# A change to a kernel

A Trainium2 kernel in Tile. Each change is traced through the code before it is run; then its result is given, and at the end why.

## The inputs

From the reference program:

~~~python
kernel_name = 'mk_gnn_resnorm_d1_gnn_r8_5393a1'
~~~

The reference program's inputs, by name, type and shape:

~~~text
x: float32 [6250, 128]
src: int32 [206250]
dst: int32 [206250]
edge_attr_32: float32 [206250, 32]
edge_attr_32_n2: float32 [206250, 32]
edge_weight: float32 [206250]
L0_gnn_rad_W1: float32 [32, 128]
L0_gnn_rad_b1: float32 [128]
L0_gnn_rad_W2: float32 [128, 128]
L0_gnn_rad_b2: float32 [128]
L0_gnn_sph_W1: float32 [32, 128]
L0_gnn_sph_b1: float32 [128]
L0_gnn_sph_W2: float32 [128, 128]
L0_gnn_sph_b2: float32 [128]
L0_gnn_Wq: float32 [128, 128]
L0_gnn_Wk: float32 [128, 128]
L0_gnn_Wv: float32 [128, 128]
~~~

## The kernel

This version passes the check below. Parts that the changes do not touch are left out, as marked.

~~~python
import math
from contextlib import ExitStack
import numpy as np
import concourse.bass as bass
import concourse.tile as tile
from concourse import mybir
from concourse.bass import ds
from concourse.masks import make_identity
from concourse._compat import with_exitstack
F32 = mybir.dt.float32
BF16 = mybir.dt.bfloat16
U8 = mybir.dt.uint8
I32 = mybir.dt.int32
AF = mybir.ActivationFunctionType
OP = mybir.AluOpType
AX = mybir.AxisListType
PSUM = bass.MemoryType.PSUM
DRAM = bass.MemoryType.DRAM
SP = mybir.EngineType.SP
ACT = mybir.EngineType.Activation
WAIT = mybir.DependencyInfo(mybir.DependencyClass.Sync, mybir.DependencyReason.DATA)
P = 128
N = 6250
D = 128
HEADS = 8
HD = D // HEADS
R = 32
E = 206250
GT = 16
QT = 4
NQ = GT // QT
NG = math.ceil(E / (P * GT))
NT = NG * GT
EG = P * GT
EQ = P * QT
QUADS = math.ceil(E / EQ)
PAIRS = math.ceil(NG / 2)
NB = math.ceil(N / P)
NBC = 7
ROWS = (NB + 1) * P
W = 32
LB = 4
ROW_BYTES = 2 * D * 4
XQ = 8
SOON = 24
MSGS = 10
ACTS = 8
RING = 16
ROW_TILES = 60
ROW_FIRST = 8
ROW_LAST = 401
ROW_LEAD = 6
ROW_ACT = 68
ROW_LOAD = 6
ROW_CARRY = 2
ROW_UNITS = {SP: 32, ACT: 32}
XU = 4
WRITE_LAG = 3
READY_LAG = 2
MAGIC = float(0x5f3759df)
ROW_SEMS = 8
CHECK = 20
XL = 3
X_FREE = 2
X_OLD = 10
FEATS_OLD = 5
NEIGHBORS = 16.0
EPS = 1e-5
SCALE = 1.0 / (math.sqrt(HD) * NEIGHBORS)
@with_exitstack
def gnn_kernel(ctx, tc, x, src, dst, weight, edges, rad_W1, rad_b1, rad_W2, rad_b2,
               sph_W1, sph_b1, sph_W2, sph_b2, Wq, Wk, Wv, out):
    nc = tc.nc
    const = ctx.enter_context(tc.tile_pool(name="const", bufs=1))
    dram = ctx.enter_context(tc.tile_pool(name="dram", bufs=1, space=DRAM))
    kv_tab = dram.tile([NB * P, 2 * D], F32, name="kv_tab")
    rel_lin = dram.tile([2, PAIRS, GT, P], BF16, name="rel_lin")
    rel_pair = dram.tile([PAIRS, NQ, NQ, 2, EQ], BF16, name="rel_pair")
    acc = dram.tile([ROWS, D], F32, name="acc")
    wkv = const.tile([P, 2 * D], F32, name="wkv")
    wq = const.tile([P, D], F32, name="wq")
    dst_i = const.tile([P, NT], I32, name="dst_i")
    src_i = const.tile([P, NT], I32, name="src_i")
    src_x = const.tile([P, math.ceil(XQ / NQ) * GT], I32, name="src_x")
    src_s = const.tile([P, SOON * QT], I32, name="src_s")
    scale = const.tile([P, NT], F32, name="scale")
    w1 = const.tile([P, D], F32, name="w1")
    w2 = const.tile([P, 2, D], F32, name="w2")
    b1 = const.tile([P, 2], F32, name="b1")
    b2 = const.tile([P, 2], F32, name="b2")
    bsum = const.tile([P, 1], F32, name="bsum")
    brow = const.tile([P, QT, D], BF16, name="brow")
    onesb = const.tile([P, P], BF16, name="onesb")
    ident = const.tile([P, P], F32, name="ident")
    col = const.tile([P, P], F32, name="col")
    row = const.tile([P, 1], F32, name="row")
    roww = const.tile([P, 1], F32, name="roww")
    ones = const.tile([P, P], F32, name="ones")
    eps = const.tile([P, 1], F32, name="eps")
    rel = const.tile([P, NT], F32, name="rel")
    gb_i = const.tile([1, NG], I32, name="gb_i")
    off = const.tile([P, NG, NQ], F32, name="off")
    rowq = const.tile([P, NG], F32, name="rowq")
    rowp = const.tile([P, NG], F32, name="rowp")
    gb = const.tile([P, NG], F32, name="gb")
    step = const.tile([P, NG - 1], F32, name="step")
    ends = const.tile([P, 8], F32, name="ends")
    general = const.tile([1, 1], I32, name="general")
    gp = ctx.enter_context(tc.tile_pool(name="group", bufs=2))
    ep = ctx.enter_context(tc.tile_pool(name="edge", bufs=2))
    acts = [ep.tile([P, EQ], F32, name=f"act_{n}", bufs=1) for n in range(ACTS)]
    aux = ctx.enter_context(tc.tile_pool(name="aux", bufs=1, space=PSUM))
    side = aux.tile([P, QT * P], F32, name="side")
    colp, rowwp = side[:, :P], side[:, P:P + 1]
    alphas = side[:, 2 * P:2 * P + QT * HEADS].rearrange("p (t h) -> p t h", h=HEADS)
    def quad_of(name, bufs, width=D):
        return ep.tile([P, QT, width], F32, name=name, bufs=bufs)
    def gather(o, table, index):
        return nc.gpsimd.indirect_dma_start(
            out=o, out_offset=None, in_=table,
            in_offset=bass.IndirectOffsetOnAxis(ap=index, axis=0))
    order = [g * NQ + j for g in range(NG) for j in (0, 2, 1, 3) if g * NQ + j < QUADS]
    row_at = [ROW_FIRST + (n + 1) * (ROW_LAST - ROW_FIRST) // ROW_TILES for n in range(ROW_TILES)]
    row_quads = {order[i] for i in row_at}
    row_of = {}
    row_done = {}
# ... lines 127 to 131 left out
    row_sems = [tc.alloc_semaphore(f"rows_{n}") for n in range(ROW_SEMS)]
    row_count = [0] * ROW_SEMS
    kv_sems = [tc.alloc_semaphore(f"kv_{n}") for n in range(RING + 1)]
    kv_count = [0] * (RING + 1)
    kv_done = {}
    def next_rows(engine, n, loads=True):
        left = rows_left[engine]
        n = min(n, owed[engine])
        while n > 0 and left and (loads or left[0][0] == 1):
            cost, issue = left.pop(0)
            issue()
            n -= cost
            owed[engine] -= cost
    r_of = {}
    feats_of, relb_of, act_of, kv_of, hot_of, hotT_of, x_of, q_of, msg_of = ({} for _ in range(9))
    po_of, part_of, to_of, tot_of, xT_of, y0_of, kq_of, pick_of, pq_of, pw_of = ({} for _ in range(10))
    def gathers(q, mark=None):
        kv = quad_of("kv", RING, 2 * D)
        at = len(kv_done) % RING
        for t in range(QT - 1 if q in row_quads else QT):
# ... lines 152 to 159 left out
            if mark is not None:
                tc.add_manual_dep(o.ins, mark.ins.name, WAIT, reason="no gather ahead of TensorE")
        kv_of[q] = kv
        kv_done[q] = kv_sems[at], kv_count[at]
    def open_tile(k, at_i):
# ... lines 165 to 167 left out
        def rows_by(engine, name, a, b):
            regs = {}
            def load(e, m):
                regs.update(zip(range(e, e + m), nc.values_load_multi_w_load_instructions(
                    at_i[q % P:q % P + 1, q // P, e:e + m], engines=(name,), min_val=0,
                    max_val=(N - 1) * ROW_BYTES,
                    skip_runtime_bounds_check_because="senders are nodes")[1]))
            def row(p):
                o = engine.dma_start(row_of[q][p:p + 1, 0, :].bitcast(U8),
                                     table[:, ds(regs.pop(p), ROW_BYTES)])
                tc.no_tile_sem_insts.add(o.ins.name)
                tc.add_to_no_dep_group(f"rows_{q}", o.ins)
                o.then_inc(row_sems[k % ROW_SEMS], 16)
                row_count[k % ROW_SEMS] += 16
                row_done[q] = row_sems[k % ROW_SEMS], row_count[k % ROW_SEMS]
                row_issued[q] = row_issued.get(q, 0) + 1
# ... lines 184 to 188 left out
            rows_left[name] += items
            return sum(cost for cost, _ in items)
        n = P - ROW_ACT
        row_open.append({SP: rows_by(nc.sync, SP, 0, n), ACT: rows_by(nc.scalar, ACT, n, P)})
    def load_rows(i, at_i):
        tiles = min(max((i - ROW_FIRST + ROW_LEAD) * ROW_TILES / (ROW_LAST - ROW_FIRST), 0), ROW_TILES)
        while len(row_open) < math.ceil(tiles):
            open_tile(len(row_open), at_i)
        for engine in owed:
            due = sum(min(max(tiles - k, 0), 1) * work[engine] for k, work in enumerate(row_open))
            owed[engine] += math.ceil(due) - row_dealt[engine]
            row_dealt[engine] = math.ceil(due)
        next_rows(SP, owed[SP])
        next_rows(ACT, owed[ACT] - (ROW_CARRY if tiles < ROW_TILES else 0))
    def kv_parts(q, t):
        if q not in row_quads:
            return [(t, kv_of[q][:, t, :])]
        return [(slice(0, QT - 1), kv_of[q][:, :QT - 1, :]), (slice(QT - 1, QT), row_of[q])]
    def pair_of(u):
        return range(2 * u, min(2 * u + 2, NG))
    def load_feats(u, mark=None):
        pair = pair_of(u)
        feats = gp.tile([P, 2, EG // 2], F32, name="feats")
        for g in pair:
            feats_of[g] = feats[:, g - pair[0], :]
        o = nc.sync.dma_start(feats[:, :len(pair), :],
                              edges[pair[0]:pair[-1] + 1].rearrange("g p e -> p g e"))
        if mark is not None:
            tc.add_manual_dep(o.ins, mark.ins.name, WAIT, reason="one signal of TensorE a quad")
    def quads_in(g):
        return min(NQ, QUADS - g * NQ)
    def load_rel(u, pool, bufs):
        pair = pair_of(u)
        n = len(pair) * EQ
        relb = pool.tile([P, 2 * EQ], BF16, name="relb", bufs=bufs)
        for g in pair:
            relb_of[g] = relb[:, (g - pair[0]) * EQ:(g - pair[0] + 1) * EQ]
        r = rel_pair[u].rearrange("j n h e -> (j n) (h e)")[:, :n]
        nc.sync.dma_start(relb[:, :n], r[:, None, :].to_broadcast([NQ * NQ, W // NQ, n]))
    made = []
    def pick(g):
        n = quads_in(g)
        pick_of[g] = gp.tile([P, NQ, W], F32, name="pick")
        nc.vector.tensor_tensor(
            pick_of[g][:, :n, :], colp[:, None, :W].to_broadcast([P, n, W]),
            off[:, g, :n, None].to_broadcast([P, n, W]), op=OP.is_equal)
    def turn_q(g, pt):
        n = quads_in(g)
        o = nc.tensor.matmul(pt[:, :n * W], x_of[g], pick_of[g][:, :n, :], start=True, stop=True)
        for m in made:
            tc.declare_no_dep(o.ins, m.ins, reason="VectorE has read it")
        xT_of[g] = gp.tile([P, P], F32, name="xT")
        return lambda: nc.scalar.activation(xT_of[g][:, :n * W], pt[:, :n * W], AF.Copy)
    def make_q(g, pt):
        n = quads_in(g) * W
        nc.tensor.matmul(pt[:n, :D], xT_of[g][:, :n], wq, start=True, stop=True)
        q_of[g] = gp.tile([P, D], F32, name="q")
        return lambda: nc.scalar.activation(q_of[g][:n, :], pt[:n, :D], AF.Copy, scale=SCALE)
    def one_hots_T(g):
        hotT_of[g] = gp.tile([P, EQ], F32, name="hotT")
        nc.vector.tensor_tensor(hotT_of[g], relb_of[g], rowwp.to_broadcast([P, EQ]),
                                op=OP.is_equal)
    def one_hots(g):
        hot_of[g] = gp.tile([P, GT, W], F32, name="hot", bufs=3)
        nc.vector.tensor_tensor(
            hot_of[g], rel[:, g * GT:(g + 1) * GT, None].to_broadcast([P, GT, W]),
            colp[:, None, :W].to_broadcast([P, GT, W]), op=OP.is_equal)
    def rows_from(table, at):
        return table.bitcast(U8).rearrange("n b -> (n b)")[ds(at, P * D * 4)].rearrange(
            "(p b) -> p b", p=P)
    def load_x(g, mark=None):
        if g not in r_of:
            n = min(XU, NG - g)
            rows = nc.values_load_multi_w_load_instructions(
                gb_i[:1, g:g + n], engines=(SP,), min_val=0, max_val=(N - P) * D * 4,
                skip_runtime_bounds_check_because="the table is clamped to it")[1]
            r_of.update(zip(range(g, g + n), rows))
        x_of[g] = gp.tile([P, D], F32, name="x", bufs=XL + 4)
        o = nc.sync.dma_start(x_of[g].bitcast(U8), rows_from(x, r_of[g]))
        if mark is not None:
            tc.add_manual_dep(o.ins, mark.ins.name, WAIT, reason="one signal of TensorE a quad")
    manual = ctx.enter_context(ExitStack())
    manual.enter_context(tc.manual_schedule())
    nc.sync.dma_start(src_x, src[:, :math.ceil(XQ / NQ) * GT])
    nc.scalar.dma_start(wkv[:, :D], Wk)
    nc.scalar.dma_start(wkv[:, D:], Wv)
    nc.scalar.dma_start(wq, Wq)
    make_identity(nc, ident)
    nc.gpsimd.iota(col, pattern=[[1, P]], base=0, channel_multiplier=0,
                   allow_small_or_imprecise_dtypes=True)
    nc.gpsimd.iota(row, pattern=[[1, 1]], base=0, channel_multiplier=1,
                   allow_small_or_imprecise_dtypes=True)
    nc.vector.memset(ones, 1.0)
    nc.vector.memset(eps, EPS)
    lit = const.tile([P, 1], F32, name="lit")
# ... lines 284 to 286 left out
    with tc.tile_pool(name="nodes", bufs=1) as nodes, \
            tc.tile_pool(name="nodes_ps", bufs=2, space=PSUM) as nps:
        chunks = [(c, min(QT, NB - c)) for c in range(0, NB, QT)]
        quads_x = order[:XQ]
        xs_of, mark_of = {}, {}
        smalls = []
# ... lines 293 to 296 left out
        def load_nodes(k):
            c, n = chunks[k]
            xs = acts[k % ACTS].rearrange("p (t d) -> p t d", d=D)
            xs_of[k] = xs
            full = min(n, N // P - c)
            if full > 0:
                nc.sync.dma_start(xs[:, :full, :],
                                  x[c * P:(c + full) * P, :].rearrange("(p n) d -> p n d", p=P))
            if full < n:
                nc.vector.memset(xs[:, full, :], 0.0)
                nc.sync.dma_start(xs[:N - (c + full) * P, full, :], x[(c + full) * P:, :])
        def gather_x(q, mark=None):
            xs_of[q, "x"] = xs = quad_of("msg", MSGS)
            for t in range(QT):
                o = gather(xs[:, t, :], x, src_x[:, q * QT + t:q * QT + t + 1])
                if mark is not None:
                    tc.add_manual_dep(o.ins, mark.ins.name, WAIT, reason="TensorE is in time")
        def turn(k, n):
            pt = nps.tile([P, QT, P], F32, name="pt", bufs=3)
            for i in range(n):
                nc.tensor.transpose(pt[:, i, :], xs_of[k][:, i, :], ident)
            xT_of[k] = nodes.tile([P, QT, P], F32, name="xT", bufs=4)
            nc.scalar.activation(xT_of[k][:, :n, :], pt[:, :n, :], AF.Copy)
        def k_and_v(k, n):
            kvs = quad_of("kv", RING, 2 * D)
            for h in range(0, n, 2):
                m = min(2, n - h)
                pk = nps.tile([P, 2, 2 * D], F32, name="pk", bufs=3)
                for i in range(m):
                    mark_of[k] = nc.tensor.matmul(pk[:, i, :], xT_of[k][:, h + i, :], wkv,
                                                  start=True, stop=True)
                nc.vector.tensor_copy(kvs[:, h:h + m, :], pk[:, :m, :])
            return kvs
        def store(k, kvs):
            c, n = chunks[k]
            nc.sync.dma_start(kv_tab[c * P:(c + n) * P, :].rearrange("(p n) d -> p n d", p=P),
                              kvs[:, :n, :])
        qbs = []
        relT = nodes.tile([P, math.ceil(NT / P), P], BF16, name="relT")
        df = rel[:1, :NG * NQ]
        b_in = nodes.tile([P, 2, D], F32, name="b_in")
        b_left = nodes.tile([P, D], F32, name="b_left")
        b_part = nodes.tile([P, D], BF16, name="b_part")
        b_all = nodes.tile([P, D], F32, name="b_all")
        b_row = nodes.tile([P, 3], F32, name="b_row")
# ... lines 342 to 356 left out
        def firsts():
            nc.vector.tensor_copy(df, dst_i[:1, ::QT])
        def starts():
            pq = nps.tile([P, NG * NQ], F32, name="pb", bufs=1)
            nc.tensor.matmul(pq, ones[:1, :], df, start=True, stop=True)
            nc.vector.tensor_scalar(pq, pq, float(N - W), 0.0, op0=OP.min, op1=OP.max)
            qbs.append(pq.rearrange("p (g j) -> p g j", j=NQ))
        def receivers(part):
            g = slice(part * NG // 4, (part + 1) * NG // 4)
            t = slice(g.start * GT, g.stop * GT)
            relv, dstv = (v[:, t].rearrange("p (g j t) -> p g j t", j=NQ, t=QT) for v in (rel, dst_i))
            nc.vector.tensor_tensor(
                relv, dstv, qbs[0][:, g, :, None].to_broadcast([P, g.stop - g.start, NQ, QT]),
                op=OP.subtract)
# ... lines 371 to 384 left out
        def steps():
            nc.vector.tensor_tensor(step, gb[:, 1:], gb[:, :NG - 1], op=OP.subtract)
            nc.vector.tensor_scalar(rowp[:, 1:], step, -1.0, row, op0=OP.mult, op1=OP.add)
            nc.vector.memset(rowp[:, :1], -1.0)
        def turn_rel(t):
            n = min(P, NT - t)
            pt = nps.tile([P, QT, P], F32, name="pt", bufs=3)
            nc.tensor.transpose(pt[:n, 0, :], rel[:, t:t + n], ident)
            nc.scalar.activation(relT[:n, t // P, :], pt[:n, 0, :], AF.Copy)
# ... lines 394 to 409 left out
        def first_rel():
            turn_rel(0)
            store_rel(0, 1)
        AHEAD = RING - 2
# ... lines 414 to 416 left out
        def first_q(f):
            q0.append(nps.tile([P, NG * NQ], F32, name="pb", bufs=1)[:, :P])
            f(0, q0[-1])()
# ... lines 420 to 422 left out
        for part in range(1, 4):
# ... lines 424 to 427 left out
        warm = nps.tile([P, NG * NQ], F32, name="pb", bufs=1)
# ... lines 429 to 472 left out
    with tc.tile_pool(name="ps", bufs=1, space=PSUM) as pp, tc.tile_pool(name="loop", bufs=1) as lp:
        turns = [pp.tile([P, EQ], F32, name=f"pq_{n}") for n in range(2)]
        def next_bank():
            turns.append(turns.pop(0))
            return turns[-1]
        def hidden_of(q, i):
            g, j = divmod(q, NQ)
            r0, c0 = 2 * R * (j // 2) + i * R, EQ * (j % 2)
            act_of[q, i] = pp.tile([P, EQ], F32, name="ph", bufs=2)
            return nc.tensor.matmul(act_of[q, i], w1[r0:r0 + R, :],
                                    feats_of[g][r0:r0 + R, c0:c0 + EQ], start=True, stop=True)
        def biases(q):
            f = (q % NQ ^ 1) * W
            pw = pp.tile([P, EQ], F32, name="pw", bufs=2)
            nc.tensor.matmul(pw, onesb[f:f + 3, :], brow[f:f + 3].rearrange("p t d -> p (t d)"),
                             start=True, stop=False)
            pw_of[q] = pw.rearrange("p (t d) -> p t d", d=D)
        def q_at_edges(q):
            g, j = divmod(q, NQ)
            b = slice(j * W, (j + 1) * W)
            pq_of[q] = next_bank().rearrange("p (t d) -> p t d", d=D)
            made.clear()
            for t in range(QT):
                if t == QT // 2:
                    biases(q)
                o = nc.tensor.matmul(pq_of[q][:, t, :], hotT_of[g][b, t * P:(t + 1) * P],
                                     q_of[g][b, :], start=True, stop=True)
                made.append(o)
            return o
        def after(o, mark, reason="one signal of TensorE a quad"):
            tc.add_manual_dep(o.ins, mark.ins.name, WAIT, reason=reason)
        def first_layers(q):
            return [hidden_of(q, i) for i in range(2)][-1]
        silu_by = []
        def silus(q, mark, between=None):
            for i in range(2):
                act = acts[len(silu_by) % ACTS]
                o = nc.scalar.activation(act, act_of[q, i], AF.Silu, bias=b1[:, i:i + 1])
                if len(silu_by) >= ACTS:
                    tc.declare_no_dep(o.ins, silu_by[-ACTS].ins, reason="TensorE has read it")
                silu_by.append(o)
                if i == 0:
                    after(o, mark)
                act_of[q, i] = act
                if i == 0 and between:
                    between()
        def weigh(q):
            pw = pw_of[q]
            for t in range(QT):
                for i in range(2):
                    o = nc.tensor.matmul(pw[:, t, :], act_of[q, i][:, t * P:(t + 1) * P], w2[:, i, :],
                                         start=False, stop=(t == QT - 1 and i == 1))
            return o
        def multiply(q, mark=None, t=slice(0, QT)):
            if t.start == 0:
                kq_of[q] = quad_of("kq", 3)
            assert q not in row_issued or row_issued[q] == P
            waits = [(f"{name}_{q}", done[q]) for name, done in (("rows", row_done), ("kv", kv_done))
                     if t.start == 0 and q in done]
            if q == order[-1] and t.stop == QT:
                waits.append(("kv_last", (kv_sems[RING], kv_count[RING])))
            for group, done in waits:
                o = nc.vector.wait_ge(*done)
                tc.declare_fence(o.ins, group=group)
            for u, kv in kv_parts(q, t):
                o = nc.vector.tensor_tensor(kq_of[q][:, u, :], pq_of[q][:, u, :], kv[:, :, :D],
                                            op=OP.mult)
                if mark is not None:
                    after(o, mark)
        def scores(q, t=slice(0, QT), weighted=True):
            n = t.stop - t.start
            m = kq_of[q][:, t, :]
            nc.vector.tensor_tensor(m, pw_of[q][:, t, :], m, op=OP.mult)
            alpha = alphas[:, t, :]
            nc.vector.tensor_reduce(alpha, m.rearrange("p t (h e) -> p t h e", e=HD), AX.X, OP.add)
            if not weighted:
                return alpha
            nc.vector.tensor_tensor(
                alpha, alpha,
                scale[:, q * QT + t.start:q * QT + t.stop, None].to_broadcast([P, n, HEADS]),
                op=OP.mult)
            return alpha
        def messages(q, alpha, t=slice(0, QT)):
            if t.start == 0:
                msg_of[q] = quad_of("msg", MSGS)
            for u, kv in kv_parts(q, t):
                n = u.stop - u.start
                nc.vector.tensor_tensor(
                    msg_of[q][:, u, :].rearrange("p t (h e) -> p t h e", e=HD),
                    kv[:, :, D:].rearrange("p t (h e) -> p t h e", e=HD),
                    alpha[:, u.start - t.start:u.stop - t.start, :, None].to_broadcast(
                        [P, n, HEADS, HD]), op=OP.mult)
        def sum_quads(g, t, j=None):
            if g not in po_of:
                po_of[g] = pp.tile([P, D], F32, name="po")
            for j in range(NQ) if j is None else (j,):
                o = nc.tensor.matmul(po_of[g][j * W:(j + 1) * W, :], hot_of[g][:, j * QT + t, :],
                                     msg_of[g * NQ + j][:, t, :], start=(t == 0), stop=(t == QT - 1))
            return o
        def wide_one_hots(q):
            t = slice(q * QT, (q + 1) * QT)
            d = gp.tile([P, QT], F32, name="d", bufs=NQ)
            nc.vector.tensor_copy(d, dst_i[:, t])
            nc.vector.tensor_scalar(d, d, gb[:, q // NQ:q // NQ + 1], None, op0=OP.subtract)
            hot_of[q, "wide"] = lp.tile([P, QT, P], F32, name="hots", bufs=3)
            nc.vector.tensor_tensor(hot_of[q, "wide"], d[:, :, None].to_broadcast([P, QT, P]),
                                    colp[:, None, :].to_broadcast([P, QT, P]), op=OP.is_equal)
        def weigh_wide(q):
            for t in range(QT):
                hot = hot_of[q, "wide"][:, t, :]
                nc.scalar.activation(hot, hot, AF.Identity, scale=scale[:, q * QT + t:q * QT + t + 1],
                                     bias=ends[:, 7:8])
        def sum_wide(q, t, start=False, stop=False):
            nc.tensor.matmul(po_of[q // NQ], hot_of[q, "wide"][:, t, :], msg_of[q][:, t, :],
                             start=start, stop=stop)
        def place(g):
            to = to_of[g] = gp.tile([P, 2, P], F32, name="to" if g < NG - 2 else f"to_{NG - g}",
                                    bufs=2 if g < NG - 2 else 1)
            if g < NG - 1:
                nc.vector.tensor_scalar(to[:, 0, :], colp, rowq[:, g:g + 1], None, op0=OP.is_equal)
            nc.vector.tensor_scalar(to[:, 1, :], colp, rowp[:, g:g + 1], None, op0=OP.is_equal)
        def part_sums(g):
            n = quads_in(g) * W
            part_of[g] = gp.tile([P, D], F32, name="part")
            nc.scalar.activation(part_of[g][:n, :], po_of[g][:n, :], AF.Copy)
        def sum_group(g, bank=None, whole=False):
            n, part, to = quads_in(g) * W, part_of[g], to_of[g]
            ph = pp.tile([P, EQ], F32, name=bank, bufs=2) if bank else next_bank()
            nc.tensor.matmul(ph[:, :D], to[:n, 0, :], part[:n, :], start=True, stop=(g == 0))
            if g:
                nc.tensor.matmul(ph[:, :D], to[:, 1, :], tot_of[g - 1], start=False, stop=True)
            tot_of[g] = gp.tile([P, D], F32, name="tot")
            copy = lambda: nc.scalar.activation(tot_of[g], ph[:, :D], AF.Copy)
            return (copy, ph) if whole else copy
        def first_of(g):
            return max(g - (g - (NG - LB)) % LB, 0)
        def y0(g):
            return y0_of[first_of(g)][0][:, g - first_of(g), :]
        def moments(g, total, added=None):
            first = first_of(g)
            if g == first:
                y0_of[g] = (lp.tile([P, LB, D], F32, name="y0", bufs=3), gp.tile([P, LB, 2], F32, name="mv"))
            y, mv = y0_of[first]
            k = g - first
            if added is None:
                nc.vector.tensor_tensor(y[:, k, :], total, x_of[g], op=OP.add)
            st = gp.tile([P, 6], F32, name="st")
            nc.vector.bn_stats(st, y[:, k, :] if added is None else added)
            nc.vector.bn_aggr(mv[:, k, :], st)
        def shifts(a, b, rs):
            first, n = first_of(a), b - a
            shift = gp.tile([P, LB], F32, name="shift")
            nc.vector.scalar_tensor_tensor(shift[:, :n], y0_of[first][1][:, a - first:b - first, 0],
                                           -1.0, rs[:, :n], op0=OP.mult, op1=OP.mult)
            return shift
        def scaled(g, rs, shift, slot, total=None):
            y = y0_of[first_of(g)][0][:, g - first_of(g), :]
            nc.scalar.activation(y, y if total is None else total, AF.Identity, scale=rs, bias=shift)
            written.append((g, y, slot))
        root_steps = []
        def inverse_roots(a, b):
            n = b - a
            v, rs, h = (gp.tile([P, LB], F32, name=name) for name in ("v", "rs", "h"))
            v, r, h = v[:, :n], rs[:, :n], h[:, :n]
            def begin(i):
                nc.vector.tensor_scalar(v, y0_of[a][1][:, :n, 1], EPS, None, op0=OP.add)
                nc.vector.tensor_scalar(r.bitcast(I32), v.bitcast(I32), -0.5, MAGIC, op0=OP.mult, op1=OP.add)
            def newton(i):
                nc.vector.tensor_tensor(h, r, r, op=OP.mult)
                nc.vector.scalar_tensor_tensor(h, h, -0.5, v, op0=OP.mult, op1=OP.mult)
                nc.vector.scalar_tensor_tensor(r, h, 1.5, r, op0=OP.add, op1=OP.mult)
            def end(i):
                newton(i)
                shift = shifts(a, b, rs)
                for g in range(a, b):
                    ready.append((g, rs[:, g - a:g - a + 1], shift[:, g - a:g - a + 1]))
                ready_at.append(min(i + READY_LAG, (NG - 1) * NQ - 2))
            root_steps.extend((begin, newton, newton, end))
        def statistics(g):
            moments(g, tot_of[g])
            if g < NG - LB and first_of(g + 1) > g:
                inverse_roots(first_of(g), g + 1)
        def write_rows(n=1, slot=None):
            for _ in range(min(n, len(written))):
                if slot is not None and slot < written[0][2] + WRITE_LAG:
                    return
                g, y, _ = written.pop(0)
                nc.sync.dma_start(rows_from(out, r_of.pop(g)), y.bitcast(U8))
        def outside(o, values, low, high):
            lo = gp.tile([values.shape[0], 2], F32, name="lo", bufs=2)
            nc.vector.tensor_reduce(lo[:, 0:1], values, AX.X, OP.min)
            nc.vector.tensor_reduce(lo[:, 1:2], values, AX.X, OP.max)
            nc.vector.tensor_scalar(lo[:, 0:1], lo[:, 0:1], float(low), None, op0=OP.is_lt)
            nc.vector.scalar_tensor_tensor(o, lo[:, 1:2], float(high), lo[:, 0:1],
                                           op0=OP.is_gt, op1=OP.add)
# ... lines 668 to 672 left out
        def verdict():
            pe = pp.tile([P, D], F32, name="po")
            nc.tensor.matmul(pe[:1, :8], ones[:, :1], ends, start=True, stop=True)
            found = gp.tile([1, 1], F32, name="found")
            nc.vector.tensor_reduce(found, pe[:1, :8], AX.X, OP.add)
            nc.vector.tensor_scalar(general, found, 0.0, None, op0=OP.is_gt)
        rows_f = quad_of("kq", 3).rearrange("p t d -> p (t d)")[:, :QUADS]
        at_i = lp.tile([P, math.ceil(QUADS / P), P], I32, name="at_i")
        def turn_rows():
            pt = next_bank().rearrange("p (t d) -> p t d", d=P)
            full = QUADS // P
            for i in range(full + 1):
                n = min(P, QUADS - i * P)
                nc.tensor.transpose(pt[:n, i, :], rows_f[:, i * P:i * P + n], ident)
            nc.vector.tensor_copy(at_i[:, :full, :], pt[:, :full, :])
            nc.vector.tensor_copy(at_i[:n, full, :], pt[:n, full, :])
        written, ready, ready_at = [], [], []
        load_rel(1, lp, 2)
        silus(order[0], first_layers(order[0]))
        pick(1)
        q_at_edges(order[0])
        mark = first_layers(order[1])
        silus(order[1], mark)
        gathers(order[AHEAD - 1], mark)
        nc.scalar.activation(rows_f, src_i[:, QT - 1:QUADS * QT:QT], AF.Copy, scale=float(ROW_BYTES))
        multiply(order[0])
        mark = weigh(order[0])
        seen = [mark] * X_OLD
        for g in range(NG - 1):
            for slot, j in enumerate((0, 2, 1, 3)):
                q = g * NQ + j
                i = g * NQ + slot
                turned, past, last = None, seen[-X_OLD], seen[-1]
                if slot == 0 and g == CHECK + len(checks) + 1:
                    verdict()
                if slot == 0:
                    turned = turn_q(g + 1, next_bank())
                if slot == 1 and 2 <= g:
                    turned = sum_group(g - 2)
                if slot == 2:
                    turned = make_q(g + 1, next_bank())
                if 1 <= g:
                    for t in ((), (0, 1), (2,), (3,))[slot]:
                        mark = sum_quads(g - 1, t)
                first_layers(order[i + 2])
                mark = q_at_edges(order[i + 1])
                seen.append(mark)
                weigh(order[i + 1])
                def copies():
                    next_rows(ACT, 1, loads=False)
                    if turned:
                        turned()
                    if 1 <= g and slot == 3:
                        part_sums(g - 1)
                    next_rows(ACT, 1, loads=False)
                silus(order[i + 2], mark, copies)
                if ready and ready_at[-1] <= i:
                    scaled(*ready.pop(0), i)
                if i + AHEAD < len(order):
                    gathers(order[i + AHEAD], last)
                multiply(order[i + 1], mark)
                messages(q, scores(q))
                if slot == 0:
                    if g + XL < NG:
                        load_x(g + XL, past)
                if slot == 1 and g % 2 == 0 and 2 <= g and g + 2 < NG:
                    load_feats((g + 2) // 2, seen[-FEATS_OLD])
                if slot == 2 and g % 2 == 1 and g + 3 < NG:
                    load_rel((g + 3) // 2, lp, 2)
                if slot == 0 and 1 <= g:
                    one_hots(g)
                if slot == 1:
                    one_hots_T(g + 1)
                    if g + 2 < NG:
                        pick(g + 2)
                if slot == (2 if g < NG - 2 else 0) and 1 <= g:
                    place(g - 1)
                if slot == 1:
                    write_rows(1, i)
                for _ in range(min(len(root_steps), 1 if g < NG - 2 else 2)):
                    root_steps.pop(0)(i)
                if slot == (3 if g < NG - 2 else 2):
                    if 2 <= g:
                        statistics(g - 2)
                if slot == 3:
                    if CHECK <= g < CHECK + len(checks):
                        checks[g - CHECK]()
                if g == NG - 4 and slot == 0:
                    place(NG - 2)
                if g == NG - 4 and slot == 1:
                    wide_one_hots(order[-1])
                if g == NG - 4 and slot == 3:
                    place(NG - 1)
                if g == NG - 3 and slot in (0, 2):
                    wide_one_hots(order[slot // 2 - 3])
                if g == NG - 2 and slot == 0:
                    n = nc.values_load(general, min_val=0, max_val=1)
                if g == NG - 3 and slot in (1, 3):
                    weigh_wide(order[slot // 2 - 3])
                if g == NG - 2 and slot == 1:
                    weigh_wide(order[-1])
                if i == 0:
                    turn_rows()
                load_rows(i, at_i)
        g, (a, b, c) = NG - 1, order[-3:]
        first_layers(c)
        mark = q_at_edges(b)
        weigh(b)
        silus(c, mark)
        while ready:
            scaled(*ready.pop(0), 0)
        sd = gp.tile([P, LB], F32, name="sd")
        rs = gp.tile([P, LB], F32, name="rs")
        def roots(a, b):
            i, j = a - (NG - LB), b - (NG - LB)
            nc.scalar.activation(sd[:, i:j], y0_of[NG - LB][1][:, i:j, 1], AF.Sqrt, bias=eps)
        def inverses(a, b):
            i, j = a - (NG - LB), b - (NG - LB)
            nc.vector.reciprocal(rs[:, i:j], sd[:, i:j])
        def normalized(g, engine, total):
            i, y = g - (NG - LB), y0(g)
            engine.tensor_scalar(y, total, y0_of[NG - LB][1][:, i, 0:1], rs[:, i:i + 1],
                                 op0=OP.subtract, op1=OP.mult)
            return y
        def sum_added(g, bank):
            ph = bank[:, D:2 * D]
            nc.tensor.matmul(ph, ident, x_of[g], start=True, stop=False)
            nc.tensor.matmul(ph, to_of[g][:, 0, :], part_of[g], start=False, stop=False)
            nc.tensor.matmul(ph, to_of[g][:, 1, :], tot_of[g - 1], start=False, stop=True)
            return ph
        def scaled_and_sent(g, total):
            i = g - (NG - LB)
            inverses(g, g + 1)
            shift = shifts(g, g + 1, rs[:, i:i + 1])
            scaled(g, rs[:, i:i + 1], shift[:, 0:1], 0, total)
            write_rows(1)
        first, second = slice(0, QT - 1), slice(QT - 1, QT)
        roots(g - 3, g - 2)
        write_rows(len(written))
        messages(a, scores(a, weighted=False))
        multiply(b, mark)
        mark = q_at_edges(c)
        turned, bank = sum_group(g - 2, "ph", True)
        y2 = sum_added(g - 2, bank)
        for t in range(QT):
            sum_quads(g - 1, t)
        turned()
        part_sums(g - 1)
        scaled_and_sent(g - 3, None)
        weigh(c)
        turned, bank = sum_group(g - 1, "ph", True)
        y1 = sum_added(g - 1, bank)
        messages(b, scores(b, weighted=False))
        po_of[g] = pp.tile([P, D], F32, name="po")
        nc.tensor.matmul(po_of[g], ident, x_of[g], start=True, stop=False)
        for q in (a, b):
            for t in range(QT):
                sum_wide(q, t)
        moments(g - 2, None, added=y2)
        roots(g - 2, g - 1)
        turned()
        nc.tensor.matmul(po_of[g], to_of[g][:, 1, :], tot_of[g - 1], start=False, stop=False)
        multiply(c, mark, first)
        scaled_and_sent(g - 2, y2)
        alpha = scores(c, first, weighted=False)
        moments(g - 1, None, added=y1)
        roots(g - 1, g)
        messages(c, alpha, first)
        for t in range(QT - 1):
            sum_wide(c, t)
        multiply(c, None, second)
        scaled_and_sent(g - 1, y1)
        messages(c, scores(c, second, weighted=False), second)
        sum_wide(c, QT - 1, stop=True)
        moments(g, None, added=po_of[g])
        roots(g, g + 1)
        inverses(g, g + 1)
        normalized(g, nc.vector, po_of[g])
        nc.sync.dma_start(out[N - P:, :], y0(g))
        assert not written and not ready
    manual.close()
    def scatter_add(index, values):
        nc.gpsimd.indirect_dma_start(out=acc, out_offset=bass.IndirectOffsetOnAxis(ap=index, axis=0),
                                     in_=values, in_offset=None, compute_op=OP.add)
    def general_group(g):
        with tc.tile_pool(name="lg", bufs=1) as lg, tc.tile_pool(name="lb", bufs=1) as lb, \
                tc.tile_pool(name="lps", bufs=1, space=PSUM) as pp:
            feats = lg.tile([P, EG // 2], F32, name="feats_l")
            nc.sync.dma_start(feats, edges[ds(g, 1)].rearrange("o p e -> (o p) e"))
            cols = ds(g * GT, GT)
            src_g = lg.tile([P, GT], I32, name="src_g")
            nc.vector.tensor_copy(src_g, src_i[:, cols])
            dst_g = lg.tile([P, GT], I32, name="dst_g")
            nc.vector.tensor_copy(dst_g, dst_i[:, cols])
            dstf_g = lg.tile([P, GT], F32, name="dstf_g")
            nc.vector.tensor_copy(dstf_g, dst_g)
            scale_g = lg.tile([P, GT], F32, name="scale_g")
            nc.vector.tensor_copy(scale_g, scale[:, cols])
            for j in range(NQ):
                kv = lb.tile([P, QT, 2 * D], F32, name="kv_l")
                qe = lb.tile([P, QT, D], F32, name="qe_l")
                xe = lb.tile([P, QT, D], F32, name="xe_l")
# ... lines 875 to 877 left out
                px = pp.tile([P, QT, P], F32, name="px_l")
                for t in range(QT):
                    nc.tensor.transpose(px[:, t, :], xe[:, t, :], ident)
                nc.vector.tensor_copy(xe, px)
                pq = pp.tile([P, QT, D], F32, name="pq_l")
                for t in range(QT):
                    nc.tensor.matmul(pq[:, t, :], xe[:, t, :], wq, start=True, stop=True)
                nc.vector.tensor_scalar(qe, pq, SCALE, None, op0=OP.mult)
                r0, c0 = 2 * R * (j // 2), EQ * (j % 2)
                act = lb.tile([P, 2, EQ], F32, name="act_l")
                for i in range(2):
                    ph = pp.tile([P, EQ], F32, name="ph_l")
                    r = slice(r0 + i * R, r0 + (i + 1) * R)
                    nc.tensor.matmul(ph, w1[r, :], feats[r, c0:c0 + EQ], start=True, stop=True)
                    nc.scalar.activation(act[:, i, :], ph, AF.Silu, bias=b1[:, i:i + 1])
                pt = pp.tile([P, EQ], F32, name="pt_l")
                for i in range(2):
                    nc.tensor.matmul(pt, w2[:, i, :], act[:, i, :], start=(i == 0), stop=(i == 1))
                wt = act[:, 0, :]
                nc.vector.tensor_scalar(wt, pt, bsum, None, op0=OP.add)
                pw = pp.tile([P, QT, D], F32, name="pw_l")
                for t in range(QT):
                    nc.tensor.transpose(pw[:, t, :], wt[:, t * P:(t + 1) * P], ident)
                m = qe
                nc.vector.tensor_tensor(m, qe, kv[:, :, :D], op=OP.mult)
                nc.vector.tensor_tensor(m, m, pw, op=OP.mult)
                alpha = lb.tile([P, QT, HEADS], F32, name="alpha_l")
                nc.vector.tensor_reduce(alpha, m.rearrange("p t (h e) -> p t h e", e=HD), AX.X, OP.add)
                nc.vector.tensor_tensor(
                    alpha, alpha,
                    scale_g[:, j * QT:(j + 1) * QT, None].to_broadcast([P, QT, HEADS]), op=OP.mult)
                msg = xe
                nc.vector.tensor_tensor(
                    msg.rearrange("p t (h e) -> p t h e", e=HD),
                    kv[:, :, D:].rearrange("p t (h e) -> p t h e", e=HD),
                    alpha[:, :, :, None].to_broadcast([P, QT, HEADS, HD]), op=OP.mult)
                for t in range(QT):
                    d = dstf_g[:, j * QT + t:j * QT + t + 1]
                    pd = pp.tile([P, P], F32, name="pd")
                    nc.tensor.transpose(pd, d.to_broadcast([P, P]), ident)
                    same = lb.tile([P, P], F32, name="same")
                    nc.vector.tensor_scalar(same, pd, d, None, op0=OP.is_equal)
                    earlier = lb.tile([P, P], F32, name="earlier")
                    nc.vector.tensor_tensor(earlier, same, before, op=OP.mult)
                    to = lb.tile([P, 4], F32, name="to")
                    nc.vector.tensor_reduce(to[:, 0:1], earlier, AX.X, OP.max)
                    nc.vector.tensor_tensor(to[:, 1:2], spare, d, op=OP.subtract)
                    nc.vector.tensor_tensor(to[:, 2:3], to[:, 1:2], to[:, 0:1], op=OP.mult)
                    to_i = lb.tile([P, 1], I32, name="to_i")
                    nc.vector.tensor_tensor(to_i, to[:, 2:3], d, op=OP.add)
                    ps = pp.tile([P, D], F32, name="ps_l")
                    nc.tensor.matmul(ps, same, msg[:, t, :], start=True, stop=True)
                    part = lb.tile([P, D], F32, name="part_l")
                    nc.scalar.activation(part, ps, AF.Copy)
                    scatter_add(to_i, part)
    def general_rows(r):
        with tc.tile_pool(name="ln", bufs=1) as lp:
            a = lp.tile([P, D], F32, name="a")
            nc.sync.dma_start(a, acc[ds(r, P), :])
            st = lp.tile([P, 6], F32, name="st_l")
            nc.vector.bn_stats(st, a)
            mv = lp.tile([P, 2], F32, name="mv_l")
            nc.vector.bn_aggr(mv, st)
            sd = lp.tile([P, 1], F32, name="sd_l")
            nc.scalar.activation(sd, mv[:, 1:2], AF.Sqrt, bias=eps)
            rs = lp.tile([P, 1], F32, name="rs_l")
            nc.vector.reciprocal(rs, sd)
            y = lp.tile([P, D], F32, name="y_l")
# ... lines 946 to 949 left out
    with held.Else():
        before = const.tile([P, P], F32, name="before")
        nc.vector.tensor_scalar(before, col, row, None, op0=OP.is_lt)
        spare = const.tile([P, 1], F32, name="spare")
# ... lines 954 to 960 left out
_WEIGHTS = ["rad_W1", "rad_b1", "rad_W2", "rad_b2", "sph_W1", "sph_b1", "sph_W2", "sph_b2",
            "Wq", "Wk", "Wv"]
def _columns(v, mode):
    return np.pad(np.asarray(v), (0, NT * P - E), mode=mode).reshape(NT, P).T
def _features(*both):
    halves = [np.pad(np.asarray(v), ((0, NT * P - E), (0, 0))).reshape(NG, 2, EG // 2, R)
              for v in both]
    return np.stack(halves, axis=2).transpose(0, 1, 2, 4, 3).reshape(NG, P, EG // 2)
def kernel(**inputs):
# ... lines 970 to 981 left out
    for name, v in given.items():
        v = np.ascontiguousarray(v)
        arrays[f"in_{name}"] = v
        args.append(nc.dram_tensor(f"in_{name}", v.shape, mybir.dt.from_np(v.dtype),
                                   kind="ExternalInput").ap())
    out = nc.dram_tensor("out_0", (N, D), F32, kind="ExternalOutput").ap()
# ... lines 988 to 991 left out
~~~

## The check

Each version is built for the chip and then run in the instruction-level simulator with its race detector on. The run must end, and the outputs must be finite and agree with the reference within bounds. A version can fail by a data race, a semaphore race, a deadlock, NaN or inf, wrong values, a read of memory that it has not written, or a refusal by the build. The simulator fills memory that was never written with NaN and refuses most reads of bytes that still belong to an earlier tile. Tile gives a tile its slot at its first write; tiles of one tag take their slots in the order in which the code first writes them, while other ready work may be reordered; a deadlock over slots is found when the kernel is built.

## Change 1, to the kernel above

~~~diff
--- before.py
+++ after.py
@@ -60,6 +60,7 @@
 MAGIC = float(0x5f3759df)
 ROW_SEMS = 8
 CHECK = 20
+ENDS = 9
 XL = 3
 X_FREE = 2
 X_OLD = 10
@@ -248,8 +249,8 @@
         hotT_of[g] = gp.tile([P, EQ], F32, name="hotT")
         nc.vector.tensor_tensor(hotT_of[g], relb_of[g], rowwp.to_broadcast([P, EQ]),
                                 op=OP.is_equal)
-    def one_hots(g):
-        hot_of[g] = gp.tile([P, GT, W], F32, name="hot", bufs=3)
+    def one_hots(g, pool=None):
+        hot_of[g] = (pool or gp).tile([P, GT, W], F32, name="hot", bufs=1 if pool else 3)
         nc.vector.tensor_tensor(
             hot_of[g], rel[:, g * GT:(g + 1) * GT, None].to_broadcast([P, GT, W]),
             colp[:, None, :W].to_broadcast([P, GT, W]), op=OP.is_equal)
@@ -574,7 +575,7 @@
             d = gp.tile([P, QT], F32, name="d", bufs=NQ)
             nc.vector.tensor_copy(d, dst_i[:, t])
             nc.vector.tensor_scalar(d, d, gb[:, q // NQ:q // NQ + 1], None, op0=OP.subtract)
-            hot_of[q, "wide"] = lp.tile([P, QT, P], F32, name="hots", bufs=3)
+            hot_of[q, "wide"] = lp.tile([P, QT, P], F32, name="hots")
             nc.vector.tensor_tensor(hot_of[q, "wide"], d[:, :, None].to_broadcast([P, QT, P]),
                                     colp[:, None, :].to_broadcast([P, QT, P]), op=OP.is_equal)
         def weigh_wide(q):
@@ -582,14 +583,12 @@
                 hot = hot_of[q, "wide"][:, t, :]
                 nc.scalar.activation(hot, hot, AF.Identity, scale=scale[:, q * QT + t:q * QT + t + 1],
                                      bias=ends[:, 7:8])
-        def sum_wide(q, t, start=False, stop=False):
-            nc.tensor.matmul(po_of[q // NQ], hot_of[q, "wide"][:, t, :], msg_of[q][:, t, :],
-                             start=start, stop=stop)
+        def sum_wide(q, o, t, stop=False):
+            nc.tensor.matmul(o, hot_of[q, "wide"][:, t, :], msg_of[q][:, t, :], start=False, stop=stop)
         def place(g):
             to = to_of[g] = gp.tile([P, 2, P], F32, name="to" if g < NG - 2 else f"to_{NG - g}",
                                     bufs=2 if g < NG - 2 else 1)
-            if g < NG - 1:
-                nc.vector.tensor_scalar(to[:, 0, :], colp, rowq[:, g:g + 1], None, op0=OP.is_equal)
+            nc.vector.tensor_scalar(to[:, 0, :], colp, rowq[:, g:g + 1], None, op0=OP.is_equal)
             nc.vector.tensor_scalar(to[:, 1, :], colp, rowp[:, g:g + 1], None, op0=OP.is_equal)
         def part_sums(g):
             n = quads_in(g) * W
@@ -757,20 +756,20 @@
                 if slot == 3:
                     if CHECK <= g < CHECK + len(checks):
                         checks[g - CHECK]()
-                if g == NG - 4 and slot == 0:
+                if g == NG - ENDS and slot == 0:
+                    n = nc.values_load(general, min_val=0, max_val=1)
+                if g == NG - ENDS + 1 and slot == 0:
                     place(NG - 2)
-                if g == NG - 4 and slot == 1:
+                if g == NG - ENDS + 1 and slot == 1:
                     wide_one_hots(order[-1])
-                if g == NG - 4 and slot == 3:
+                if g == NG - ENDS + 2 and slot == 0:
                     place(NG - 1)
-                if g == NG - 3 and slot in (0, 2):
-                    wide_one_hots(order[slot // 2 - 3])
-                if g == NG - 2 and slot == 0:
-                    n = nc.values_load(general, min_val=0, max_val=1)
-                if g == NG - 3 and slot in (1, 3):
-                    weigh_wide(order[slot // 2 - 3])
-                if g == NG - 2 and slot == 1:
+                    part_of[NG - 1] = lp.tile([P, D], F32, name="part_end")
+                    nc.vector.memset(part_of[NG - 1], 0.0)
+                if g == NG - ENDS + 2 and slot == 1:
                     weigh_wide(order[-1])
+                if g == NG - ENDS + 2 and slot == 3:
+                    one_hots(NG - 1, lp)
                 if i == 0:
                     turn_rows()
                 load_rows(i, at_i)
@@ -794,60 +793,57 @@
             engine.tensor_scalar(y, total, y0_of[NG - LB][1][:, i, 0:1], rs[:, i:i + 1],
                                  op0=OP.subtract, op1=OP.mult)
             return y
-        def sum_added(g, bank):
-            ph = bank[:, D:2 * D]
-            nc.tensor.matmul(ph, ident, x_of[g], start=True, stop=False)
-            nc.tensor.matmul(ph, to_of[g][:, 0, :], part_of[g], start=False, stop=False)
-            nc.tensor.matmul(ph, to_of[g][:, 1, :], tot_of[g - 1], start=False, stop=True)
-            return ph
-        def scaled_and_sent(g, total):
+        def scaled_and_sent(g):
             i = g - (NG - LB)
             inverses(g, g + 1)
             shift = shifts(g, g + 1, rs[:, i:i + 1])
-            scaled(g, rs[:, i:i + 1], shift[:, 0:1], 0, total)
+            scaled(g, rs[:, i:i + 1], shift[:, 0:1], 0)
             write_rows(1)
         first, second = slice(0, QT - 1), slice(QT - 1, QT)
         roots(g - 3, g - 2)
         write_rows(len(written))
-        messages(a, scores(a, weighted=False))
+        messages(a, scores(a))
         multiply(b, mark)
         mark = q_at_edges(c)
-        turned, bank = sum_group(g - 2, "ph", True)
-        y2 = sum_added(g - 2, bank)
+        weigh(c)
+        turned, total2 = sum_group(g - 2, "ph", True)
         for t in range(QT):
             sum_quads(g - 1, t)
+        end = next_bank()[:, :D]
+        nc.tensor.matmul(end, ident, x_of[g], start=True, stop=False)
         turned()
         part_sums(g - 1)
-        scaled_and_sent(g - 3, None)
-        weigh(c)
-        turned, bank = sum_group(g - 1, "ph", True)
-        y1 = sum_added(g - 1, bank)
-        messages(b, scores(b, weighted=False))
-        po_of[g] = pp.tile([P, D], F32, name="po")
-        nc.tensor.matmul(po_of[g], ident, x_of[g], start=True, stop=False)
+        scaled_and_sent(g - 3)
+        messages(b, scores(b))
+        turned, total1 = sum_group(g - 1, "ph", True)
+        at = [slice(q % NQ * W, (q % NQ + 1) * W) for q in (a, b)]
         for q in (a, b):
             for t in range(QT):
-                sum_wide(q, t)
-        moments(g - 2, None, added=y2)
+                sum_quads(g, t, q % NQ)
+        multiply(c, mark, first)
+        turned()
+        alpha = scores(c, first, weighted=False)
+        for r in at:
+            nc.scalar.activation(part_of[g][r, :], po_of[g][r, :], AF.Copy)
+        messages(c, alpha, first)
+        moments(g - 2, total2[:, :D])
         roots(g - 2, g - 1)
-        turned()
-        nc.tensor.matmul(po_of[g], to_of[g][:, 1, :], tot_of[g - 1], start=False, stop=False)
-        multiply(c, mark, first)
-        scaled_and_sent(g - 2, y2)
-        alpha = scores(c, first, weighted=False)
-        moments(g - 1, None, added=y1)
+        nc.tensor.matmul(end, to_of[g][:, 1, :], tot_of[g - 1], start=False, stop=False)
+        n = quads_in(g) * W
+        nc.tensor.matmul(end, to_of[g][:n, 0, :], part_of[g][:n, :], start=False, stop=False)
+        for t in range(QT - 1):
+            sum_wide(c, end, t)
+        multiply(c, None, second)
+        scaled_and_sent(g - 2)
+        messages(c, scores(c, second, weighted=False), second)
+        sum_wide(c, end, QT - 1, stop=True)
+        moments(g - 1, total1[:, :D])
         roots(g - 1, g)
-        messages(c, alpha, first)
-        for t in range(QT - 1):
-            sum_wide(c, t)
-        multiply(c, None, second)
-        scaled_and_sent(g - 1, y1)
-        messages(c, scores(c, second, weighted=False), second)
-        sum_wide(c, QT - 1, stop=True)
-        moments(g, None, added=po_of[g])
+        moments(g, None, added=end)
         roots(g, g + 1)
+        scaled_and_sent(g - 1)
         inverses(g, g + 1)
-        normalized(g, nc.vector, po_of[g])
+        normalized(g, nc.vector, end)
         nc.sync.dma_start(out[N - P:, :], y0(g))
         assert not written and not ready
     manual.close()
~~~

### Trace

1. The hunks, in order.
 - `ENDS = 9`: a constant.
 - `one_hots(g, pool=None)`: an optional pool, with tag "hot", bufs 1 in that pool.
 - `wide_one_hots`: tag "hots" goes from 3 slots to 1 (`lp` has bufs=1).
 - `sum_wide(q, o, t, stop)`: output passed in, start always False.
 - `place`: `to[:, 0, :]` is now also written for group NG-1.
 - Main loop: `n = nc.values_load(general...)`, both `place` calls, `wide_one_hots`, `weigh_wide` move earlier; new tile `part_end` with a memset; `one_hots(NG - 1, lp)`.
 - Tail: `sum_added` removed; `scaled_and_sent` loses `total`; quads a and b go through `po`, quad c through a bank `end`; a new `n = quads_in(g) * W`.

2. Constants. NG = ceil(206250/2048) = 101, NT = 1616, QUADS = ceil(206250/512) = 403. Group 100 holds quads 400, 401, 402, so `quads_in(100)` = 3. `order[-3:]` is (400, 402, 401): a=400 (j=0), b=402 (j=2), c=401 (j=1). ENDS=9 gives triggers at g=92, 93 and 94, all inside `range(NG - 1)` = 0..99.

3. Space in `lp`. "hots" falls from 3 × 2048 to 2048 bytes. New are "hot" at 16·32·4 = 2048 and `part_end` at 512. The net is −1536 bytes per partition. Only one `wide_one_hots` call remains, so one slot suffices.

4. Does `one_hots(100, lp)` read written bytes? It reads `rel[:, 1600:1616]`, within the 1616 columns; `receivers` with part 3 covers g up to 101·4//4 = 101, so group 100 is written. `colp` lies in the `aux` bank, still open. `hot_of[100]` is written at g=94 slot 3, long before the tail reads it.

5. Does `place(100)` read an unwritten `rowq[:, 100]`? The tile is [P, NG], so the index is in range. Its writer lies in omitted lines, so nothing printed shows a gap, and no failure is built on it.

6. Do a and b produce the right rows? `sum_quads(100, t, q % NQ)` uses j=0 and j=2: outputs `po[0:32]` and `po[64:96]`, stationary `hot_of[100][:, j*4+t, :]`, start at t=0 and stop at t=3. The Trainium skill's PSUM page states that the start flag clears bits over the bank in the written 32-partition quadrants only; the two groups lie in different quadrants, so neither disturbs the other. `po` has one slot; `po_of[99]` is read by `part_sums(g - 1)`, emitted before the first write of `po_of[100]`.

7. `part_of[100]` is memset to 0.0 on all 128 rows at g=94, then rows 0:32 and 64:96 are copied by ScalarE. The product takes `[:96]`, so rows 32:64 (quad c's) contribute zero, finite. `scores(a)` and `scores(b)` are now weighted, matching unweighted one-hots; c remains unweighted with `weigh_wide(order[-1])`. The scale is applied exactly once per quad.

8. Bank `end`. `q_at_edges(b)` took one of the two `turns` banks, `q_at_edges(c)` the other; `next_bank()` then returns b's. Its reader, `multiply(b, mark)`, is emitted before, so the WAR dependency on the fixed tile is tracked. The first matmul into `end` has start=True, then all are False until `sum_wide(c, end, QT - 1, stop=True)`; no other group opens there. `pq_of[c]` sits in the other bank for both parts of `multiply(c)`.

9. Bank tag "ph", two slots: `first_layers(c)` fills both, `silus(c)` reads both. Then `total2` and `total1` take one each and no later "ph" exists, so each lives until its `moments`. `moments(g - 2, total2[:, :D])` has one PSUM input plus SBUF `x_of[98]`, legal on VectorE, and writes `y0`, which `scaled` later reads. `tot_of[99]` is written by the second `turned()`, before the `end` matmul that reads it.

10. Moving `weigh(c)` ahead: `pw_of[c]` is opened by `biases(c)` in `q_at_edges(c)`, after `scores(a)` released a's slot; with two slots, b and c coexist. `act_of[c]` comes from `silus(c)`. This closes.

11. `general` is read at g=92. `verdict()` runs at `g == CHECK + len(checks) + 1`, with CHECK = 20; the length of `checks` is in omitted lines, but the verdict would need over 70 checks to come later. The value lives in the name `n`.

12. Who else binds that `n`? In the old version, `n = nc.values_load(general, min_val=0, max_val=1)` is assigned in the body of `gnn_kernel`, not in a nested function. After it, the old tail's own body assigns no `n`; those in `scores`, `sum_group` and `part_sums` are locals. So the runtime value survives to the code after `manual.close()`, where the conditional stands (`with held.Else():`).

13. The new tail contains, at the indentation of the `with` body of `gnn_kernel`, `n = quads_in(g) * W`. A `with` block opens no scope in Python, so this rebinds the same name: `n` becomes the integer 3·32 = 96. The runtime value of `general` is lost, since it was stored nowhere else.

14. Is the lost value used? The line opening `held` is in the omitted lines 946 to 949. `held.Else()` follows a conditional on a runtime value, and the only printed load of `general` is the one stored in `n`; no printed line reads it otherwise. The conditional therefore compares 96 with a constant in Python and hands a plain bool, rather than a runtime comparison, to a construct that needs a register condition. Code emission should raise there, before anything runs. If a constant were accepted, the fallback in the `Else` would be selected or skipped statically, independent of the data.

15. Could another line restore `n` first? From the rebinding to `manual.close()` only calls, one `for t` loop and an `assert` follow; `scatter_add`, `general_group` and `general_rows` are functions with their own scopes. Nothing printed restores it.

16. Weighing. The dataflow of the tail, its banks and tags all closed; `end` was the riskiest access and is closed by `multiply(b, mark)` coming before it. The rebinding of `n` happens on every build, before any schedule matters. The forecast is a refusal while building at the conditional, with the reservation that its exact text is not printed.

Verdict before the run: the build refuses it (chance of passing: 12 in 100).

### Result

The version passed the check.

## Why change 1 passed

A near version failed with a data race:

~~~text
PsumBankConflict: PSUM bank conflict (core 0): PE WRITE(pq_0_831) and the earlier PE WRITE(pq_0_831) both use PSUM bank 1, partitions 0-31, and nothing orders them: the earlier instruction is PE instruction #8653 and engine PE is only synchronized with PE instructions through #8651. PSUM collision: two Tensor Engine matmuls from different row tiles (stationary operands at SBUF partitions 0 and 64, tiling mode 32x128) write the same PSUM bank quadrant (partitions 0-127 and 0-127) without ordering. The PE array runs different row tiles of one tiling mode concurrently; on trn2 this is NRT error 1004 (PSUM_COLLISION) at 4 or more fp32 columns per matmul and silently wrong sums at 1-2 columns.
[cut]
~~~

From that version to this one:

~~~diff
--- before.py
+++ after.py
@@ -765,4 +765,6 @@
                 if g == NG - ENDS + 2 and slot == 0:
                     place(NG - 1)
+                    part_of[NG - 1] = lp.tile([P, D], F32, name="part_end")
+                    nc.vector.memset(part_of[NG - 1], 0.0)
                 if g == NG - ENDS + 2 and slot == 1:
                     weigh_wide(order[-1])
@@ -822,5 +824,4 @@
         turned()
         alpha = scores(c, first, weighted=False)
-        part_of[g] = gp.tile([P, D], F32, name="part")
         for r in at:
             nc.scalar.activation(part_of[g][r, :], po_of[g][r, :], AF.Copy)
@@ -829,6 +830,6 @@
         roots(g - 2, g - 1)
         nc.tensor.matmul(end, to_of[g][:, 1, :], tot_of[g - 1], start=False, stop=False)
-        for r in at:
-            nc.tensor.matmul(end, to_of[g][r, 0, :], part_of[g][r, :], start=False, stop=False)
+        n = quads_in(g) * W
+        nc.tensor.matmul(end, to_of[g][:n, 0, :], part_of[g][:n, :], start=False, stop=False)
         for t in range(QT - 1):
             sum_wide(c, end, t)
~~~

The easiest place to break is bank `end`, where quads a and b must both be added. Their partial sums sit in rows 0:32 and 64:96 of `part_of[g]`. The near version issued one matmul per `r in at`, with stationary `to_of[g][r, 0, :]`. Its message names stationary operands at partitions 0 and 64 writing one bank quadrant in tiling mode 32x128, unordered. These are those two matmuls: `end` is one of the `pq` banks, and the two versions differ in no other matmul.

The deciding rule is in the message and the Trainium skill's PSUM page: different row tiles may not write one PSUM bank at the same time, and software must order them.

The passing version adds both quads with one matmul on `part_of[g][:n, :]`, where n is 3·32 = 96. No second row tile is left in that sum. Rows 32:64, which the copies skip, are now read, so `nc.vector.memset(part_of[NG - 1], 0.0)` on the new `part_end` tile makes them contribute zero. Without it those rows would be unwritten (not run).

`sum_quads` also works per quad, but its outputs go to different quadrants of `po`, with all 128 rows as stationary.

On a chip. No chip run of this version is shown, and a pass in the simulator leaves that open.

The trace in hindsight. Step 14 went wrong: "Code emission should raise there, before anything runs." Step 13's rebinding of `n` is real, but the line opening `held` is not printed. Its operand, and how the builder treats an integer, were assumed, and a 12 percent chance rested on them. The pass excludes a refusal; it does not show which branch was taken. The printed code supported only an open question.

Step 8 checked `end` for start flags and for the earlier reader, then closed. It never asked which row tiles the matmuls into that bank use. The printed slice `[:n]` starts at partition 0, and `ident`, `to_of[g][:, 1, :]` and the wide one-hots use all 128 rows; that closes the risk. Step 16's line, `multiply(b, mark)`, closes only the reuse of the bank. Step 7 rightly closed the zero rows that the product over `[:96]` reads, but did not ask why one matmul takes both quads. The byte and quad counts in steps 2 and 3 recount correctly.

To carry over. When per-quad products are merged into one PSUM bank, check the start partition of each stationary operand: unordered matmuls from different row tiles of one tiling mode that write the same PSUM bank quadrant collide, and a single wider matmul needs every skipped row to be written.
